# A change to a kernel

A Trainium2 kernel in raw Bass. Each change is traced through the code before it is run; then its result is given, and at the end why.

## The inputs

From the reference program:

~~~python
kernel_name = 'mk_xattn_ffn_d2_seqx_r8_094b08'
~~~

The reference program's inputs, by name, type and shape:

~~~text
x: float32 [4, 512, 128]
ctx_1024: float32 [4, 154, 128]
mask_BxSxS2_if1: int32 [4, 512, 154]
L0_xattn_W_Q: float32 [128, 1024]
L0_xattn_W_K: float32 [128, 1024]
L0_xattn_W_V: float32 [128, 1024]
L0_xattn_W_O: float32 [1024, 128]
L0_xattn_ln_gamma: float32 [128]
L0_xattn_ln_beta: float32 [128]
L0_ffn_sim_matrix: float32 [128, 16]
L0_ffn_gates: float32 [16]
L0_ffn_q_proj: float32 [16, 128, 64]
L0_ffn_k_proj: float32 [16, 128, 64]
L0_ffn_v_proj: float32 [16, 128, 64]
L0_ffn_o_proj: float32 [16, 64, 128]
L1_xattn_W0: float32 [128, 128]
L1_xattn_b0: float32 [128]
L1_xattn_W1: float32 [128, 128]
L1_xattn_b1: float32 [128]
L1_xattn_W2: float32 [128, 128]
L1_xattn_b2: float32 [128]
L1_xattn_W3: float32 [128, 128]
L1_xattn_b3: float32 [128]
L1_ffn_Wr: float32 [8, 128]
L1_ffn_br: float32 [8]
L1_ffn_W1: float32 [8, 512, 128]
L1_ffn_b1: float32 [8, 512]
L1_ffn_W2: float32 [8, 128, 512]
L1_ffn_b2: float32 [8, 128]
L1_ffn_gamma: float32 [128]
L1_ffn_beta: float32 [128]
~~~

## The kernel

This version passes the check below. Parts that the changes do not touch are left out, as marked.

~~~python
from contextlib import ExitStack
import numpy as np
import concourse.bass as bass
from concourse import mybir
ALU = mybir.AluOpType
ACT = mybir.ActivationFunctionType
AX = mybir.AxisListType
F32 = mybir.dt.float32
F32R = mybir.dt.float32r
BF16 = mybir.dt.bfloat16
I32 = mybir.dt.int32
B, S, D, SK = 4, 512, 128, 154
P = 128
NT = S // P
KT = 32
KP = P + KT
TAIL = SK - P
H0, DK0 = 16, 64
NE = 16
DH = 64
H1, DK1 = 16, 8
NG = 4
NX, F = 8, 512
FC = F // P
VZP = P + DK1
VTP = P + 4 * DK1
# ... lines 27 to 30 left out
SCALE1 = float(DK1) ** -0.5
def constants():
# ... lines 33 to 38 left out
    after = i[None, :] > i[:, None]
# ... lines 40 to 45 left out
    band = (r[:, None] // DK1 == np.arange(4)[None, :]).astype(np.float32)
    maxrow = np.zeros((32, 4, KP), np.float32)
# ... lines 48 to 50 left out
    pick8 = np.tile(np.eye(NX, dtype=np.float32), (3, 1))
# ... lines 52 to 55 left out
    for h in range(H1):
        at = 64 + DK1 * h if h < 8 else DK1 * (h - 8)
        vz[:, P * h + at:P * h + at + DK1] = 1
        g, j = divmod(h, 4)
        vzt[32 * j:32 * j + TAIL, P * g + at:P * g + at + DK1] = 1
# ... lines 61 to 65 left out
        self.sem, self.per_batch = sem, per_batch
    def after(self, b, k):
        assert 1 <= k <= self.per_batch
        return b * self.per_batch + k
def program(nc, a, out):
    ctx = ExitStack()
    with ctx:
# ... lines 73 to 76 left out
        def sig(name, per_batch):
            return Signal(sem(name), per_batch)
        duo = [ctx.enter_context(nc.psum_tensor(f"duo{n}", [P, 2, 512], F32)) for n in range(4)]
        bank = [duo[n // 2][:, n % 2] for n in range(8)]
# ... lines 81 to 89 left out
        pick8 = sb("pick8", [3 * NX, NX], BF16)
# ... lines 91 to 100 left out
        w_att = sb("w_att", [P, 4, D])
        b_att = sb("b_att", [P, 4])
        bq = sb("bq", [P, 1])
        bo_rows = sb("bo_rows", [P, D])
        w_r = sb("w_r", [P, NX])
        b_r = sb("b_r", [P, NX])
        w2 = sb("w2", [P, NX * FC, D])
        maxrow = sb("maxrow", [P, 4, KP], BF16)
        w1_hi = sb("w1_hi", [P, NX * F], F32R)
        w1_lo = sb("w1_lo", [P, NX * F], F32R)
        b1 = sb("b1", [P, NX * FC])
        b2_parts = sb("b2_parts", [3 * NX, 3, D], BF16)
# ... lines 113 to 123 left out
        rw4T = sb("rw4T", [3 * NX, S], BF16)
        hid = sb("hid", [P, 3, S])
        rw_b = sb("rw_b", [P, 3, S])
        acc = sb("acc", [P, S])
        ctx_T = sb("ctx_T", [P, KP])
# ... lines 129 to 131 left out
        oT = den_p = hT
# ... lines 133 to 154 left out
        _, cst, wq_T, wk_T = arena(
            ("first_keys", [P, 2 * H0 * KP], F32), ("cst", [P, 40 * P], F32), ("wq_T", [P, H0 // 2, D], F32),
            ("wk_T", [P, H0 // 2, D], F32))
        wv_T, wo_n = (t[:].rearrange("p n c -> p (n c)")[:, 0:H0 // 2 * D].rearrange("p (n c) -> p n c", c=D)
                      for t in (hid, rw_b))
        w1_raw = w2[:].rearrange("p n c -> p (n c)")
        rep_raw = cst[:, 0:4 * P].rearrange("p (n c) -> p n c", n=4)
        pick_raw = cst[0:3 * NE, 4 * P:4 * P + NE]
        pick8_raw = cst[0:3 * NX, 5 * P:5 * P + NX]
        maxrow_raw = cst[96:P, 28 * P:28 * P + 4 * KP].rearrange("p (j k) -> p j k", j=4)
        ones_f = h4_rows[:, 0]
        sim_sq, sim_ss, sim_t, sim_u, sim_r = (h4_rows[:, 1, NE * n:NE * n + NE] for n in range(5))
        b2_rest = h4_rows[0:3 * NX, 2:4]
        b2 = x4_rows[0:3 * NX, 0]
        g_hi, g_lo, sc, top_m = arena(
            ("g_hi", [P, H0 * KP], F32R), ("g_lo", [P, H0 * KP], F32R), ("sc", [P, NG + H0, S], F32),
# ... lines 171 to 181 left out
        _, qf, rz = arena(("folded_keys", [P, 2 * H0 * KP], F32), ("qf", [P, S], F32), ("rz", [P, S], F32))
        _, g_f = arena(("first_scores", [P, 2 * H0 * KP + (NG + 10) * S], F32), ("g_f", [P, 6, 3 * KP], F32))
        _, ks, qs, nm, mask_i, maskT_i, kv_f, k_hi, k_lo = arena(
            ("gated_buffers", [P, 16 * S], F32), ("ks", [P, NG, 4, KP], F32R), ("qs", [P, NG, S], F32R),
            ("nm", [P, NT, NG, 32], F32), ("mask_i", [P, NT, SK], I32), ("maskT_i", [P, 2, S], I32),
            ("kv_f", [P, KP], F32), ("k_hi", [P, KP], F32R), ("k_lo", [P, KP], F32R))
# ... lines 188 to 194 left out
        x_loaded, ctx_loaded, mask_loaded = sig("x_loaded", 16), sig("ctx_loaded", 16), sig("mask_loaded", 16 * 6)
        w2_loaded, out_ready, out_stored = sem("w2_loaded"), sig("out_ready", 1), sig("out_stored", 16)
        set_step, fold_ready, fold_stored, set_ready, set_pe, set_dve = (
            sem(n) for n in ("set_step", "fold_ready", "fold_stored", "set_ready", "set_pe", "set_dve"))
        dve_step, first_step, last_step = (
            sig("dve_step", DVE_STEPS), sig("first_step", FIRST_STEPS), sig("last_step", LAST_STEPS))
        pool_step = sig("pool_step", POOL_STEPS)
        h1_ready, h1T_psum, h1T_hi_ready, h1T_lo_ready = (
            sig("h1_ready", 4), sig("h1T_psum", 1), sig("h1T_hi_ready", 1), sig("h1T_lo_ready", 1))
        h_ready, hT_psum, hT_full, h4T_hi_ready, h4T_lo_ready = (
            sig("h_ready", 12), sig("hT_psum", 3), sig("hT_full", 3), sig("h4T_hi_ready", 1), sig("h4T_lo_ready", 1))
        o_psum, oT_stored, back_psum = sig("o_psum", 2), sig("oT_stored", 2), sig("back_psum", 3)
        x_in_biased, x_rows_biased, x4_biased = (
            sig("x_in_biased", 1), sig("x_rows_biased", 1), sig("x4_biased", 1))
        g_psum, g_stored, g_lo_ready = sig("g_psum", 6), sig("g_stored", 6), sig("g_lo_ready", 6)
        u_psum, u_stored = sig("u_psum", 5), sig("u_stored", 5)
        sc_psum, sc_stored = sig("sc_psum", 20), sig("sc_stored", 20)
        tail_max, tail_turned = sig("tail_max", 2), sig("tail_turned", 2)
        top_t_ready, top_m_ready = sig("top_t_ready", 1), sig("top_m_ready", 1)
        less_dve, less_pool, exp_ready = sig("less_dve", 12), sig("less_pool", 8), sig("exp_ready", 20)
        tail_sum, pool_sum, tail_den = sig("tail_sum", 1), sig("pool_sum", 1), sig("tail_den", 1)
        inv_t_ready, inv_m_ready = sig("inv_t_ready", 1), sig("inv_m_ready", 1)
        attn_dve, attn_pool = sig("attn_dve", 12), sig("attn_pool", 8)
        logit_psum, gate_arg, gate_exp = sig("logit_psum", 2), sig("gate_arg", 2), sig("gate_exp", 2)
        rw_ready, rwT_psum, rwT_stored = sig("rw_ready", 2), sig("rwT_psum", 2), sig("rwT_stored", 2)
        bc_psum, rh_ready, rh_used = sig("bc_psum", 24), sig("rh_ready", 24), sig("rh_used", 23)
        qkv_stored, v_psum, v_stored = (
            sig("qkv_stored", 1), sig("v_psum", 1), sig("v_stored", 1))
        s_psum, s_max, p_exp, p_norm = sig("s_psum", 4), sig("s_max", 4), sig("p_exp", 4), sig("p_norm", 4)
        pT_psum, pT_stored, att_psum, att_stored = (
            sig("pT_psum", 4), sig("pT_stored", 4), sig("att_psum", 1), sig("att_stored", 1))
        mz_ready, k_psum, k_full, k_hi_ready, k_lo_ready = (
            sig("mz_ready", 2), sig("k_psum", 1), sig("k_full", 1), sig("k_hi_ready", 1), sig("k_lo_ready", 1))
        mask_padded, fixed_ready = sig("mask_padded", 1), sig("fixed_ready", 3)
        krep_psum, ks_ready, kst_ready, v8_psum, v8_stored = (
            sig("krep_psum", 4), sig("ks_ready", 4), sig("kst_ready", 1), sig("v8_psum", 1), sig("v8_stored", 1))
        q_psum, qf_ready, count_psum, q_masked, q_hi_ready, q_lo_ready = (
            sig("q_psum", 1), sig("qf_ready", 1), sig("count_psum", 1), sig("q_masked", 1), sig("q_hi_ready", 1),
# ... lines 233 to 239 stand in the diff
        hid_used, ex_added = sig("hid_used", NX * FC), sig("ex_added", NX)
        b2_psum, acc_begun, back4_psum = sig("b2_psum", 1), sig("acc_begun", 1), sig("back4_psum", 1)
        POOL_HEADS = [12, 13, 14, 15]
        DVE_HEADS = [h for h in range(H0) if h not in POOL_HEADS]
        MIXED = [0, 1, 12, 2, 3, 13, 4, 5, 14, 6, 7, 15, 8, 9, 10, 11]
        EARLY_MAX = 3
        FRONT_BANK = [5, 1, 2]
        U_BANK = [2, 1, 3, 2, 1]
        FOLD_HEADS = [0, 1, 8, 9]
        S_BANK, PT_BANK = [1, 2, 3, 1], [0, 2, 3, 0]
        BC_BANK = [0, 1] * (NE // 2) + [0, 2] * (NE // 4)
# ... lines 251 to 256 stand in the diff
            return (FC + 1) * e
        def hidden_item(c):
            return c + c // FC + 1
        def rwT_bank(n, rows_):
            return bank[n].bitcast(BF16)[0:rows_, 0:S]
        def apart(eng):
            eng.sem_inc(passed, 1)
        def one(table, e, n=P):
            return table[:, e:e + 1].to_broadcast([table.shape[0], n])
# ... lines 266 to 274 left out
        def _(sp):
            def load_x(b):
                sp.dma_start(x_in[:], a["x"][b].rearrange("(t p) c -> p t c", p=P)).then_inc(x_loaded.sem, 16)
            def load_ctx(b):
                sp.dma_start(ctx_T[:, 0:SK], a["ctx_T"][b]).then_inc(ctx_loaded.sem, 16)
# ... lines 280 to 294 left out
            for dst, src in ((sim[:], a["sim"]), (gate[:], a["gates"].partition_broadcast(P)),
# ... lines 296 to 299 left out
                             (w_att[:], a["w_att"]), (b_att[:], a["b_att"]), (w_r[:], a["w_r"]),
                             (b_r[:], a["b_r"].partition_broadcast(P)), (b1[:], a["b1"]),
                             (bo_rows[:], a["b3"].partition_broadcast(P)),
                             (b2[0:NX], a["b2"]), (b2[NX:2 * NX], a["b2"]), (b2[2 * NX:3 * NX], a["b2"])):
# ... lines 304 to 313 left out
            def batch(b, more):
# ... lines 315 to 317 left out
                if more:
# ... lines 319 to 321 left out
                    sp.wait_ge(v8_stored.sem, v8_stored.after(b, 1))
                    sp.wait_ge(k_full.sem, k_full.after(b, 1))
# ... lines 324 to 333 left out
            sp.dma_start(w2[:], a["w2"]).then_inc(w2_loaded, 16)
# ... lines 335 to 341 left out
        def _(pool):
            pool.memset(ctx_T[:, SK:KP], 0.0).then_inc(pads_zeroed, 1)
            def batch(b):
                steps = [0]
                def link(ins):
                    steps[0] += 1
                    ins.then_inc(pool_step.sem, 1)
                    pool.wait_ge(pool_step.sem, pool_step.after(b, steps[0]))
# ... lines 350 to 384 left out
                pool.memset(qs[96:P].bitcast(F32), 0.0).then_inc(fixed_ready.sem, 1)
                pool.wait_ge(fixed_ready.sem, fixed_ready.after(b, 2))
                apart(pool)
                pool.tensor_copy(ks[96:P], maxrow[96:P].unsqueeze(1).to_broadcast([32, NG, 4, KP])).then_inc(
# ... lines 389 to 393 left out
                pool.tensor_scalar(mz[:], mask_i[:], 0.0, None, ALU.is_equal).then_inc(mz_ready.sem, 1)
                pool.tensor_scalar(mz_T[:], maskT_i[:], 0.0, None, ALU.is_equal).then_inc(mz_ready.sem, 1)
                pool.tensor_tensor(x_rows[:], x_rows[:], bo_rows[:].unsqueeze(1).to_broadcast([P, NT, D]),
                                   ALU.add).then_inc(x_rows_biased.sem, 1)
                assert steps[0] == POOL_STEPS
# ... lines 399 to 402 left out
            def low_keys(b):
                for n in range(6):
                    k = min(3, H0 - 3 * n)
                    pool.wait_ge(g_stored.sem, g_stored.after(b, n + 1))
                    src = g_f[:, n, 0:KP * k].rearrange("p (h c) -> p h c", c=KP)
                    pool.tensor_tensor(g_main(g_lo, 3 * n, k), src[:, :, 0:P], g_main(g_hi, 3 * n, k), ALU.subtract)
                    pool.tensor_tensor(g_tail(g_lo, 3 * n, k), src[:, :, P:KP], g_tail(g_hi, 3 * n, k),
# ... lines 410 to 414 left out
            for n in range(8):
                w = bass.ts(n, NX * F // 8)
# ... lines 417 to 426 left out
        def _(act):
            def store_folds(n0, n1):
                for n in range(n0, n1):
# ... lines 430 to 432 left out
                    act.activation(dst[:, h:h + 7:2], bank[n].rearrange("p (h c) -> p h c", c=D), ACT.Copy,
                                   scale=scale).then_inc(fold_stored, 1)
            def round_w1():
                act.wait_ge(experts_loaded, 16)
                for n in range(4):
                    w = bass.ts(n, NX * F // 4)
                    act.activation(w1_hi[:, w], w1_raw[:, w], ACT.Copy).then_inc(w1_rounded, 1)
            def expert_items(b, c0, c1):
                for c in range(c0, c1):
                    e, j = divmod(c, FC)
                    if j == 0:
                        act.wait_ge(item_psum.sem, item_psum.after(b, weight_item(e) + 1))
                        if e >= 3:
                            act.wait_ge(ex_added.sem, ex_added.after(b, e - 2))
                        act.activation(rw_b[:, e % 3], bank[4 + weight_item(e) % 2], ACT.Copy).then_inc(
                            item_stored.sem, 1)
                    act.wait_ge(item_psum.sem, item_psum.after(b, hidden_item(c) + 1))
                    if c >= 3:
                        act.wait_ge(hid_used.sem, hid_used.after(b, c - 2))
                    act.activation(hid[:, c % 3], bank[4 + hidden_item(c) % 2], ACT.Relu, bias=b1[:, c:c + 1]).then_inc(
                        item_stored.sem, 1)
            def store_h1T(b):
                act.wait_ge(h1T_psum.sem, h1T_psum.after(b, 1))
                act.activation(hT_hi[:], bank[4], ACT.Copy).then_inc(h1T_hi_ready.sem, 1)
            def store_keys(b, *jobs):
                for n in jobs:
                    k = min(3, H0 - 3 * n)
                    act.wait_ge(g_psum.sem, g_psum.after(b, n + 1))
                    src = bank[FRONT_BANK[n % 3]][:, 0:KP * k]
                    own = src.rearrange("p (h c) -> p h c", c=KP)
                    act.activation(g_main(g_hi, 3 * n, k), own[:, :, 0:P], ACT.Copy)
                    act.activation(g_tail(g_hi, 3 * n, k), own[:, :, P:KP], ACT.Copy)
                    act.activation(g_f[:, n, 0:KP * k], src, ACT.Copy).then_inc(g_stored.sem, 1)
            def store_scores(b, t0, t1):
                for t in range(t0, t1):
                    act.wait_ge(sc_psum.sem, sc_psum.after(b, t + 1))
                    act.activation(sc[:, t], bank[FRONT_BANK[t % 3]], ACT.Copy).then_inc(sc_stored.sem, 1)
            def store_values(b, n0, n1):
                for n in range(n0, n1):
                    act.wait_ge(u_psum.sem, u_psum.after(b, n + 1))
                    dst = u_main[:, 4 * n:4 * n + 4] if n < 4 else u_tail[:]
                    act.activation(dst.rearrange("p h c -> p (h c)"), bank[U_BANK[n]], ACT.Copy).then_inc(u_stored.sem, 1)
            def batch(b, behind=True, more=True):
                def items(c0, c1):
                    if behind:
                        expert_items(b - 1, c0, c1)
                items(0, 2)
                store_values(b, 2, 5)
# ... lines 481 to 486 stand in the diff
                    else:
# ... lines 488 to 495 stand in the diff
                    items(12, 20)
                else:
                    round_w1()
                act.wait_ge(hT_psum.sem, hT_psum.after(b, 1))
                act.activation(hT[:], bank[0], ACT.Copy).then_inc(hT_full.sem, 1)
# ... lines 501 to 509 stand in the diff
                act.activation(v_T[:], bank[3][0:DH], ACT.Copy).then_inc(qkv_stored.sem, 1)
                act.wait_ge(v_psum.sem, v_psum.after(b, 1))
                act.activation(v_dup[:, :, 0], v_bank, ACT.Copy)
                act.activation(v_dup[:, :, 1], v_bank, ACT.Copy).then_inc(v_stored.sem, 1)
                items(26, 27)
                for i in range(NT):
                    n = P * (i + 1)
                    act.wait_ge(s_max.sem, s_max.after(b, i + 1))
                    act.activation(pa[:, i, 0:n], bank[S_BANK[i]][:, 0:n], ACT.Exp, bias=col[:, 0, i:i + 1],
                                   scale=DH ** -0.5, accum_out=col[:, 1, i:i + 1]).then_inc(p_exp.sem, 1)
                items(27, 28)
                for i in range(NT):
                    act.wait_ge(pT_psum.sem, pT_psum.after(b, i + 1))
                    act.activation(p_T[:, 0:i + 1, bass.ts(i, P)],
                                   bank[PT_BANK[i]][:, 0:P * (i + 1)].rearrange("p (j q) -> p j q", q=P),
# ... lines 525 to 551 stand in the diff
                act.wait_ge(fixed_ready.sem, fixed_ready.after(b, 3))
                act.activation(ks_t[:].rearrange("p g (j k) -> p g j k", j=4), ks[:, :, :, P:KP], ACT.Copy).then_inc(
# ... lines 554 to 566 stand in the diff
                        act.wait_ge(pm_used.sem, pm_used.after(b, t - 3))
                    act.activation(pm[:, t % 4], bank[4 + t % 2], ACT.Exp).then_inc(pm_ready.sem, 1)
                if more:
                    store_h1T(b + 1)
                    store_keys(b + 1, 0, 1, 2)
                if more:
                    store_keys(b + 1, 3, 4, 5)
                    store_scores(b + 1, 0, 8)
                act.wait_ge(hT_psum.sem, hT_psum.after(b, 3))
                act.activation(hT[:], bank[0], ACT.Copy).then_inc(hT_full.sem, 1)
                act.activation(h4_hi[:], bank[0], ACT.Copy).then_inc(h4T_hi_ready.sem, 1)
# ... lines 578 to 584 left out
                act.activation(rw4T[:], rwT_bank(3, 3 * NX), ACT.Copy).then_inc(rwT_stored.sem, 1)
# ... lines 586 to 588 left out
                act.activation(acc[:], bank[3], ACT.Copy).then_inc(acc_begun.sem, 1)
# ... lines 590 to 600 left out
            batch(0, behind=False)
# ... lines 602 to 604 left out
            expert_items(B - 1, 0, NX * FC)
        @block.tensor
        def _(pe):
            def folds(n0, n1):
                for n in range(n0, n1):
                    for i in range(4):
# ... lines 611 to 613 left out
                        mm = pe.matmul(bank[n][:, bass.ts(i, P)], l[q, h // 2], r[q, h // 2], start=True, stop=True)
                    mm.then_inc(fold_ready, 1)
            def turn_in(h, dst, done=hT_psum):
                for i in range(NT):
                    mm = pe.transpose(dst[:, bass.ts(i, P)], h[:, i], ident)
                mm.then_inc(done.sem, 1)
            def turn_back(src, dst, done):
                for i in range(NT):
                    mm = pe.transpose(dst[:, bass.ts(i, P)], src[:, bass.ts(i, P)], ident)
                mm.then_inc(done.sem, 1)
# ... lines 624 to 627 left out
            def logits(dst, w, n):
                for i in range(NT):
                    mm = pe.matmul(dst[:, n * i:n * i + n], hT[:, bass.ts(i, P)], w, start=True, stop=True)
                mm.then_inc(logit_psum.sem, 1)
            def turn_weights(b, k, n, dst_rw):
                pe.wait_ge(rw_ready.sem, rw_ready.after(b, k))
                apart(pe)
                for i in range(NT):
                    mm = pe.transpose(dst_rw[:, bass.ts(i, P)], rw_parts[:, i, 0:3 * n], ident_b[:])
                mm.then_inc(rwT_psum.sem, 1)
            def expert_weights(b, e):
                i = weight_item(e)
                if i >= 2:
                    pe.wait_ge(item_stored.sem, item_stored.after(b, i - 1))
                pe.matmul(bank[4 + i % 2], one(pick8, e), rw4T[:], start=True, stop=True).then_inc(item_psum.sem, 1)
            def layer1(b, c):
                if c % FC == 0:
                    expert_weights(b, c // FC)
                i = hidden_item(c)
                if i >= 2:
# ... lines 648 to 662 stand in the diff
                turn_in(h_rows, bank[4], h1T_psum)
            def folded_keys(b, *jobs):
                for n in jobs:
                    if n == 0:
                        pe.wait_ge(ctx_loaded.sem, ctx_loaded.after(b, 16))
                    if n >= 3:
                        pe.wait_ge(g_stored.sem, g_stored.after(b, n - 2))
                    for i in range(min(3, H0 - 3 * n)):
                        mm = pe.matmul(bank[FRONT_BANK[n % 3]][:, KP * i:KP * i + KP], mq[:, 3 * n + i], ctx_T[:],
                                       start=True, stop=True)
                    mm.then_inc(g_psum.sem, 1)
# ... lines 674 to 685 left out
            def folded_values(b, n0, n1):
                for n in range(n0, n1):
# ... lines 688 to 690 left out
                    elif n == 2:
# ... lines 692 to 694 left out
                    if n < 4:
                        mm = pe.matmul(dst, ctx_T[:, 0:P], mo[:, 4 * n:4 * n + 4].rearrange("p h c -> p (h c)"),
                                       start=True, stop=True)
                    else:
                        for j in range(4):
                            mm = pe.matmul(dst[32 * j:32 * j + 32].rearrange("p (g c) -> p g c", g=NG),
                                           ctx_T[:, P:KP], mo[:].rearrange("p (g j) c -> p j g c", j=4)[:, j],
                                           start=True, stop=True, tile_position=(0, 32 * j))
                    mm.then_inc(u_psum.sem, 1)
# ... lines 704 to 706 left out
            def batch(b, behind=True, more=True):
                def steps(c0, c1):
                    if behind:
                        expert_steps(b - 1, c0, c1)
                pe.wait_ge(sc_stored.sem, sc_stored.after(b, NG + H0))
                if behind:
# ... lines 713 to 715 left out
                steps(0, 4)
                pe.wait_ge(tail_sum.sem, tail_sum.after(b, 1))
                pe.wait_ge(u_stored.sem, u_stored.after(b, 5))
                pe.matmul(bank[1], same, top_t[:], start=True, stop=True).then_inc(tail_den.sem, 1)
                steps(4, 11)
                for n, h in enumerate(MIXED):
                    if h in POOL_HEADS:
                        pe.wait_ge(attn_pool.sem, attn_pool.after(b, POOL_HEADS.index(h) + 1))
                    else:
                        pe.wait_ge(attn_dve.sem, attn_dve.after(b, DVE_HEADS.index(h) + 1))
                    pe.matmul(bank[0], u_main[:, h], sc[:, NG + h], start=(n == 0), stop=False)
                for g in range(NG):
# ... lines 728 to 742 stand in the diff
                def spread_pair(n):
                    m = NE + n
                    pe.matmul(bank[BC_BANK[m]][0:DH], one(pick, 2 * n, DH), rwT[:], start=True, stop=True)
                    pe.matmul(bank[BC_BANK[m]][DH:P], one(pick, 2 * n + 1, DH), rwT[:], start=True,
# ... lines 747 to 752 stand in the diff
                    mm = pe.matmul(bank[3][0:DH], v_w[:, e], rh[:, e % 3], start=(e == 0), stop=(e == NE - 1))
# ... lines 754 to 760 stand in the diff
                    mm = pe.transpose(v_bank[:, i], v_T[:, bass.ts(i, P)], ident[0:DH, 0:DH])
                mm.then_inc(v_psum.sem, 1)
                for i in range(NT):
                    if i == 3:
                        pe.wait_ge(p_exp.sem, p_exp.after(b, 1))
                    dst = bank[S_BANK[i]]
                    pe.matmul(dst[:, 0:P * (i + 1)], q_T[:, bass.ts(i, P)], k_T[:, 0:P * (i + 1)], start=True,
                              stop=False)
                    pe.matmul(dst[:, bass.ts(i, P)], ident_b[:], causal_b[:], start=False, stop=True).then_inc(
                        s_psum.sem, 1)
                pe.wait_ge(v_stored.sem, v_stored.after(b, 1))
                steps(25, 26)
                for i in range(NT):
                    pe.wait_ge(p_norm.sem, p_norm.after(b, i + 1))
                    if i == 3:
                        pe.wait_ge(pT_stored.sem, pT_stored.after(b, 1))
                    for j in range(i + 1):
                        mm = pe.transpose(bank[PT_BANK[i]][:, bass.ts(j, P)], pa[:, i, bass.ts(j, P)], ident)
                    mm.then_inc(pT_psum.sem, 1)
                pe.wait_ge(pT_stored.sem, pT_stored.after(b, 4))
                for j in range(NT):
                    mm = pe.matmul(bank[1][:, P * j:S], v_dup[:, j].rearrange("p a d -> p (a d)"),
                                   p_T[:, j, P * j:S], start=(j == 0), stop=(j == NT - 1))
# ... lines 784 to 789 stand in the diff
                    if n < NE // 2 - 1:
                        mm.then_inc(rh_used.sem, 1)
                    else:
# ... lines 793 to 807 stand in the diff
                    pe.matmul(dst, rep[q, 0], k_hi[q], start=True, stop=False)
# ... lines 809 to 820 stand in the diff
                pe.matmul(bank[1], w_att[:, 0], hT[:], start=True, stop=True).then_inc(q_psum.sem, 1)
# ... lines 822 to 834 stand in the diff
                        n = NG * i + g
                        if n >= 2:
                            pe.wait_ge(smax_used.sem, smax_used.after(b, n - 1))
                        for w in range(2):
                            dst = duo[n % 2][:, w, 0:2 * SK].rearrange("p (j k) -> p j k", j=2)
                            pe.matmul(dst, qs[0:96, g, bass.ts(i, P)], ks[0:96, g, 2 * w:2 * w + 2, 0:SK], start=True,
                                      stop=False)
# ... lines 842 to 856 stand in the diff
                    pe.matmul(bank[4 + t % 2], keys, qs[:, g], start=True, stop=False)
                    pe.matmul(bank[4 + t % 2], neg_b[:], mz_T[:, int(j is None)], start=False, stop=True).then_inc(
                        st_psum.sem, 1)
                scores_T(0)
                scores_T(1)
                if behind:
                    pe.wait_ge(ex_added.sem, ex_added.after(b - 1, NX - 1))
                for t, (g, j) in enumerate(ST_TILES):
                    pe.wait_ge(pm_ready.sem, pm_ready.after(b, t + 1))
                    w = vz_t[:, P * g:P * g + P] if j is None else vz[:, P * (4 * g + j):P * (4 * g + j) + P]
                    mm = pe.matmul(bank[6 + g // 2], w, pm[:, t % 4], start=(t % 10 == 0), stop=(t % 10 == 9))
                    mm.then_inc(pm_used.sem, 1)
                    if t + 2 < NG + H1:
                        scores_T(t + 2)
                    if t == 4 and behind:
                        pe.wait_ge(ex_added.sem, ex_added.after(b - 1, NX))
# ... lines 873 to 877 left out
                for i in range(NT):
                    mm = pe.matmul(bank[3][:, bass.ts(i, D)], qf[:, bass.ts(i, P)], w_att[:, 3], start=True, stop=True)
                mm.then_inc(back_psum.sem, 1)
# ... lines 881 to 888 left out
                logits(bank[3], w_r[:], NX)
# ... lines 890 to 895 left out
                turn_weights(b, 2, NX, rwT_bank(3, 3 * NX))
# ... lines 897 to 899 left out
                for n in range(3):
                    mm = pe.matmul(bank[3], b2_parts[:, n], rw4T[:], start=(n == 0), stop=(n == 2))
                mm.then_inc(b2_psum.sem, 1)
# ... lines 903 to 916 left out
            pe.matmul(bank[7][:, 0:D], b_att[:, 2:3].to_broadcast([P, P]), w_att[:, 3], start=True, stop=True).then_inc(
# ... lines 918 to 930 left out
            batch(0, behind=False)
# ... lines 932 to 938 left out
            expert_steps(B - 1, 0, NX * FC)
            pe.wait_ge(ex_added.sem, ex_added.after(B - 1, NX))
            turn_back(acc, bank[1], back4_psum)
        @block.vector
        def _(dve):
# ... lines 944 to 951 left out
            def set_link(ins):
                done[0] += 1
                ins.then_inc(set_step, 1)
# ... lines 955 to 967 left out
            def split_b2():
                dve.wait_ge(direct_loaded, 16 * 15)
                dve.tensor_scalar(bq[:], b_att[:, 0:1], SCALE1, None, ALU.mult)
# ... lines 971 to 989 left out
            def moments(src, link):
                for t in range(NT):
                    ins = dve.bn_stats(stats[:, t], src[:, t])
                link(ins)
                apart(dve)
                for t in range(NT):
                    ins = dve.bn_aggr(mv[:, t], stats[:, t])
                link(ins)
# ... lines 998 to 1005 left out
            def post_norm(y, gamma, rest, dst, link):
                moments(y, link)
                for t in range(NT):
                    ins = dve.scalar_tensor_tensor(y[:, t], y[:, t], mv[:, t, 0:1], gamma, ALU.subtract, ALU.mult)
                link(ins)
                for t in range(NT):
                    ins = dve.scalar_tensor_tensor(dst[:, t], y[:, t], ny[:, t:t + 1], rest[:, t], ALU.mult, ALU.add)
                return ins
            def first_chain(b, done):
                count = [done]
                def link(ins):
                    count[0] += 1
                    ins.then_inc(first_step.sem, 1)
# ... lines 1019 to 1043 left out
            def add_expert(b, e):
                if e == 0:
                    dve.wait_ge(acc_begun.sem, acc_begun.after(b, 1))
                dve.wait_ge(item_stored.sem, item_stored.after(b, weight_item(e) + 1))
                dve.wait_ge(hid_used.sem, hid_used.after(b, FC * (e + 1)))
                dve.tensor_tensor(rw_b[:, e % 3], bank[6 + e % 2], rw_b[:, e % 3], ALU.mult).then_inc(last_step.sem, 1)
                dve.wait_ge(last_step.sem, last_step.after(b, e + 1))
                dve.tensor_tensor(acc[:], acc[:], rw_b[:, e % 3], ALU.add).then_inc(ex_added.sem, 1)
                dve.wait_ge(ex_added.sem, ex_added.after(b, e + 1))
            def last_norm(b):
                count = [NX]
                def link(ins):
                    count[0] += 1
                    ins.then_inc(last_step.sem, 1)
# ... lines 1058 to 1063 left out
            def batch(b, behind=True, more=True):
                steps = [0]
                def link(ins):
                    steps[0] += 1
                    ins.then_inc(dve_step.sem, 1)
                    dve.wait_ge(dve_step.sem, dve_step.after(b, steps[0]))
                def add_experts(*experts):
                    if behind:
                        for e in experts:
                            add_expert(b - 1, e)
# ... lines 1074 to 1092 left out
                for h in range(EARLY_MAX, H0):
                    dve.wait_ge(sc_stored.sem, sc_stored.after(b, NG + h + 1))
                    ins = dve.tensor_tensor(top_m[:], top_m[:], sc[:, NG + h], ALU.max)
                    if h < H0 - 1:
                        link(ins)
                    else:
                        ins.then_inc(top_m_ready.sem, 1)
# ... lines 1100 to 1104 left out
                add_experts(0)
# ... lines 1106 to 1126 left out
                add_experts(1)
# ... lines 1128 to 1131 left out
                add_experts(2)
                normalise(x_rows, h_rows, link, h_ready, h_ready.after(b, 4))
                add_experts(3)
# ... lines 1135 to 1158 left out
                add_experts(4, 5)
# ... lines 1160 to 1179 left out
                row_norm(0)
                row_max(3)
                for i in range(1, NT):
                    row_norm(i)
                dve.wait_ge(att_stored.sem, att_stored.after(b, 1))
                for n in range(NE // 2):
                    weigh(NE + n, a_T[:])
                dve.wait_ge(k_hi_ready.sem, k_hi_ready.after(b, 1))
                dve.tensor_tensor(k_lo[:], kv_f[:], k_hi[:], ALU.subtract).then_inc(k_lo_ready.sem, 1)
# ... lines 1189 to 1195 stand in the diff
                    dve.tensor_tensor(ks[0:96, g], src.unsqueeze(1).to_broadcast([96, 4, KP]),
                                      band[0:96].unsqueeze(2).to_broadcast([96, 4, KP]), ALU.mult).then_inc(
                                          ks_ready.sem, 1)
                dve.wait_ge(qf_ready.sem, qf_ready.after(b, 1))
                dve.wait_ge(count_psum.sem, count_psum.after(b, 1))
# ... lines 1201 to 1206 stand in the diff
                    dve.tensor_reduce(mx[:, i, 4 * g:4 * g + 4].rearrange("p (w j) -> p w j", w=2),
                                      duo[n % 2][:, :, 0:2 * SK].rearrange("p w (j k) -> p w j k", j=2),
                                      AX.X, ALU.max).then_inc(smax_used.sem, 1)
                dve.wait_ge(smax_used.sem, smax_used.after(b, NT * NG))
                dve.wait_ge(fixed_ready.sem, fixed_ready.after(b, 3))
                m4 = mx[:].rearrange("p t (g j) -> p t g j", g=NG)
                link(dve.tensor_scalar(nm[:].bitcast(F32R)[:, :, :, 0:4], m4, -1.0, None, ALU.mult))
                dve.scalar_tensor_tensor(nm[:, :, :, 4:8], m4, -1.0, nm[:, :, :, 0:4], ALU.mult,
                                         ALU.subtract).then_inc(nm_ready.sem, 1)
                add_experts(7)
                if behind:
# ... lines 1218 to 1228 left out
                if behind:
# ... lines 1230 to 1239 left out
                link(dve.tensor_tensor(lg[:, :, 0:NX], bank[3][:, 0:NT * NX].rearrange("p (t e) -> p t e", e=NX),
                                       over_tiles(b_r[:], NX), ALU.add))
                best_two(NX)
# ... lines 1243 to 1249 left out
                dve.tensor_tensor(s1[:, :, 0:NX], s1[:, :, 0:NX], over_tokens(col[:, 3], NX), ALU.mult)
                link(dve.tensor_tensor(s2[:, :, 0:NX], s2[:, :, 0:NX], over_tokens(col[:, 2], NX), ALU.mult))
                link(dve.tensor_tensor(rw[:, :, 0:NX], s1[:, :, 0:NX], s2[:, :, 0:NX], ALU.add))
                split_weights(NX)
                assert steps[0] == DVE_STEPS, steps
# ... lines 1255 to 1261 left out
            batch(0, behind=False)
# ... lines 1263 to 1265 left out
            for e in range(NX):
                add_expert(B - 1, e)
            last_norm(B - 1)
_SHAPES = ["x", "ctx_T", "mask", "mask_T", "wq_T", "wk_T", "wv_T", "wo", "gamma0", "beta0", "sim", "gates", "q_proj",
           "k_proj", "v_proj", "o_proj", "w_att", "b_att", "w_r", "b_r", "w1", "b1", "w2", "b2", "gamma1", "beta1"]
def kernel(x, ctx_1024, mask_BxSxS2_if1, L0_xattn_W_Q, L0_xattn_W_K, L0_xattn_W_V, L0_xattn_W_O, L0_xattn_ln_gamma,
# ... lines 1272 to 1276 left out
    arrays = {
        "x": x,
        "ctx_T": ctx_1024.transpose(0, 2, 1),
# ... lines 1280 to 1285 left out
        "w_att": np.stack([np.asarray(w).T for w in (L1_xattn_W0, L1_xattn_W1, L1_xattn_W2, L1_xattn_W3)], 1),
        "b_att": np.stack([np.asarray(w) for w in (L1_xattn_b0, L1_xattn_b1, L1_xattn_b2, L1_xattn_b3)], 1),
        "w_r": L1_ffn_Wr.T, "b_r": L1_ffn_br,
        "w1": L1_ffn_W1.transpose(2, 0, 1).reshape(D, NX * F),
        "b1": L1_ffn_b1.reshape(NX * FC, P).T,
        "w2": L1_ffn_W2.transpose(0, 2, 1).reshape(NX * FC, P, D).transpose(1, 0, 2),
# ... lines 1292 to 1296 left out
    for name, value in arrays.items():
# ... lines 1298 to 1305 left out
~~~

## The check

Each version is built for the chip and then run in the instruction-level simulator with its race detector on. The run must end, and the outputs must be finite and agree with the reference within bounds. A version can fail by a data race, a semaphore race, a deadlock, NaN or inf, wrong values, a read of memory that it has not written, or a refusal by the build. The simulator fills memory that was never written with NaN and refuses most reads of bytes that still belong to an earlier tile.

## Change 1, to the kernel above

~~~diff
--- before.py
+++ after.py
@@ -233,7 +233,7 @@
             sig("q_lo_ready", 1))
         qrep_psum, qs_ready, smax_psum, smax_used = (
             sig("qrep_psum", 4), sig("qs_ready", 4), sig("smax_psum", 16), sig("smax_used", 16))
-        nm_ready, nmT_psum, nm_stored = sig("nm_ready", 1), sig("nmT_psum", 1), sig("nm_stored", 1)
+        nm_ready, nmT_psum, nm_stored = sig("nm_ready", 1), sig("nmT_psum", 1), sig("nm_stored", NG)
         st_psum, pm_ready, pm_used = sig("st_psum", 20), sig("pm_ready", 20), sig("pm_used", 20)
         pv_normed = sig("pv_normed", 1)
         item_psum, item_stored = sig("item_psum", NX + NX * FC), sig("item_stored", NX + NX * FC)
@@ -251,6 +251,7 @@
         KREP_BANK = [2, 0, 1, 3]
         ST_TILES = [(0, None), (1, None)] + [(h // 4, h % 4) for h in range(8)] + \
             [(2, None), (3, None)] + [(h // 4, h % 4) for h in range(8, H1)]
+        v8_bank = bank[7][:, 2 * P:4 * P]
         v_bank = bank[0][:, 0:NT * DH].rearrange("p (i d) -> p i d", d=DH)
         vzt_own = vz_t[:].rearrange("p (g c) -> p g c", c=VTP)
         def weight_item(e):
@@ -481,6 +482,7 @@
                 for g in range(NG):
                     act.wait_ge(less_pool.sem, less_pool.after(b, g + 1))
                     act.activation(sc[:, g], sc[:, g], ACT.Exp).then_inc(exp_ready.sem, 1)
+                items(2, 4)
                 for n, h in enumerate(MIXED):
                     if h in POOL_HEADS:
                         act.wait_ge(less_pool.sem, less_pool.after(b, NG + POOL_HEADS.index(h) + 1))
@@ -488,8 +490,8 @@
                         act.wait_ge(less_dve.sem, less_dve.after(b, DVE_HEADS.index(h) + 1))
                     act.activation(sc[:, NG + h], sc[:, NG + h], ACT.Exp).then_inc(exp_ready.sem, 1)
                     if n % 3 == 2:
-                        items(2 + n // 3, 3 + n // 3)
-                items(7, 12)
+                        items(4 + n // 3, 5 + n // 3)
+                items(9, 12)
                 act.wait_ge(o_psum.sem, o_psum.after(b, 1))
                 act.activation(oT[:], bank[0], ACT.Copy).then_inc(oT_stored.sem, 1)
                 if behind:
@@ -501,9 +503,10 @@
                 items(20, 23)
                 act.wait_ge(gate_arg.sem, gate_arg.after(b, 1))
                 act.activation(gated[:], gated[:], ACT.Exp).then_inc(gate_exp.sem, 1)
-                items(23, 26)
+                items(23, 25)
                 act.wait_ge(rwT_psum.sem, rwT_psum.after(b, 1))
                 act.activation(rwT[:], rwT_bank(2, 3 * NE), ACT.Copy).then_inc(rwT_stored.sem, 1)
+                items(25, 26)
                 act.wait_ge(rh_used.sem, rh_used.after(b, NE))
                 act.activation(q_T[:], bank[2][0:DH], ACT.Copy)
                 act.activation(k_T[:], bank[2][DH:P], ACT.Copy)
@@ -525,27 +528,26 @@
                                    ACT.Copy).then_inc(pT_stored.sem, 1)
                 act.wait_ge(att_psum.sem, att_psum.after(b, 1))
                 act.activation(a_T[:], bank[1], ACT.Copy).then_inc(att_stored.sem, 1)
-                act.wait_ge(o_psum.sem, o_psum.after(b, 2))
-                act.activation(oT[:], bank[3], ACT.Copy).then_inc(oT_stored.sem, 1)
                 act.wait_ge(k_psum.sem, k_psum.after(b, 1))
-                act.activation(kv_f[:], bank[2][:, 0:KP], ACT.Identity, bias=b_att[:, 1:2]).then_inc(k_full.sem, 1)
+                act.activation(kv_f[:], bank[7][:, 0:KP], ACT.Identity, bias=b_att[:, 1:2]).then_inc(k_full.sem, 1)
                 act.wait_ge(k_full.sem, k_full.after(b, 1))
                 act.activation(k_hi[:], kv_f[:], ACT.Copy).then_inc(k_hi_ready.sem, 1)
                 if not behind:
                     act.wait_ge(vz_loaded, 32)
                 act.wait_ge(v8_psum.sem, v8_psum.after(b, 1))
                 act.activation(vz[:].rearrange("p (h c) -> p h c", c=VZP)[:, :, 0:DK1],
-                               bank[0][:, 0:P].rearrange("p (h d) -> p h d", d=DK1), ACT.Copy)
+                               v8_bank[:, 0:P].rearrange("p (h d) -> p h d", d=DK1), ACT.Copy)
                 for j in range(4):
                     q = slice(32 * j, 32 * j + 32)
                     ins = act.activation(vzt_own[q, :, DK1 * j:DK1 * j + DK1],
-                                         bank[0][q, P:2 * P].rearrange("p (g c) -> p g c", g=NG)[
+                                         v8_bank[q, P:2 * P].rearrange("p (g c) -> p g c", g=NG)[
                                              :, :, DK1 * j:DK1 * j + DK1], ACT.Copy)
                 ins.then_inc(v8_stored.sem, 1)
+                act.wait_ge(o_psum.sem, o_psum.after(b, 2))
+                act.activation(oT[:], bank[3], ACT.Copy).then_inc(oT_stored.sem, 1)
                 items(28, 31)
                 act.wait_ge(hT_psum.sem, hT_psum.after(b, 2))
                 act.activation(hT[:], bank[3], ACT.Copy).then_inc(hT_full.sem, 1)
-                items(31, 32)
                 act.wait_ge(q_psum.sem, q_psum.after(b, 1))
                 act.activation(qf[:], bank[1], ACT.Identity, bias=bq[:], scale=SCALE1).then_inc(qf_ready.sem, 1)
                 act.wait_ge(ks_ready.sem, ks_ready.after(b, 4))
@@ -554,13 +556,13 @@
                     kst_ready.sem, 1)
                 act.wait_ge(q_masked.sem, q_masked.after(b, 1))
                 act.activation(q_hi[:], qm[:], ACT.Copy).then_inc(q_hi_ready.sem, 1)
+                items(31, 32)
                 for g in range(NG):
                     act.wait_ge(qrep_psum.sem, qrep_psum.after(b, g + 1))
                     act.activation(qs[0:96, g], bank[g][0:96], ACT.Copy).then_inc(qs_ready.sem, 1)
                 act.wait_ge(nmT_psum.sem, nmT_psum.after(b, 1))
                 for g in range(NG):
-                    ins = act.activation(qs[96:104, g], bank[0][32 * g:32 * g + 8], ACT.Copy)
-                ins.then_inc(nm_stored.sem, 1)
+                    act.activation(qs[96:104, g], bank[0][32 * g:32 * g + 8], ACT.Copy).then_inc(nm_stored.sem, 1)
                 for t in range(NG + H1):
                     act.wait_ge(st_psum.sem, st_psum.after(b, t + 1))
                     if t >= 4:
@@ -648,15 +650,19 @@
                     pe.wait_ge(item_stored.sem, item_stored.after(b, i - 1))
                 w = bass.ts(c, P)
                 split3(bank[4 + i % 2], w1_hi[:, w], w1_lo[:, w], h4_hi[:], h4_lo[:]).then_inc(item_psum.sem, 1)
+            def layer2(b, c):
+                e, j = divmod(c, FC)
+                if j == 0 and e >= 2:
+                    pe.wait_ge(ex_added.sem, ex_added.after(b, e - 1))
+                pe.wait_ge(item_stored.sem, item_stored.after(b, hidden_item(c) + 1))
+                pe.matmul(bank[6 + e % 2], w2[:, c], hid[:, c % 3], start=(j == 0), stop=(j == FC - 1)).then_inc(
+                    hid_used.sem, 1)
             def expert_steps(b, c0, c1):
-                for c in range(c0, c1):
-                    e, j = divmod(c, FC)
-                    if j == 0 and e >= 2:
-                        pe.wait_ge(ex_added.sem, ex_added.after(b, e - 1))
-                    pe.wait_ge(item_stored.sem, item_stored.after(b, hidden_item(c) + 1))
-                    pe.matmul(bank[6 + e % 2], w2[:, c], hid[:, c % 3], start=(j == 0), stop=(j == FC - 1)).then_inc(
-                        hid_used.sem, 1)
-                    if c + 2 < NX * FC:
+                for half in range(int(2 * c0), int(2 * c1)):
+                    c = half // 2
+                    if half % 2 == 0:
+                        layer2(b, c)
+                    elif c + 2 < NX * FC:
                         layer1(b, c + 2)
             def turn_h1(b):
                 pe.wait_ge(h1_ready.sem, h1_ready.after(b, 4))
@@ -728,15 +734,18 @@
                     pe.wait_ge(attn_pool.sem, attn_pool.after(b, len(POOL_HEADS) + g + 1))
                     mm = pe.matmul(bank[0], u_tail[:, g], sc[:, g], start=False, stop=(g == NG - 1))
                 mm.then_inc(o_psum.sem, 1)
+                steps(11, 11.5)
                 pe.wait_ge(oT_stored.sem, oT_stored.after(b, 1))
                 turn_back(oT, bank[2], back_psum)
-                steps(11, 18)
+                steps(11.5, 18)
                 pe.wait_ge(h_ready.sem, h_ready.after(b, 4))
                 turn_in(h_rows, bank[0])
+                steps(18, 18.5)
                 pe.wait_ge(hT_full.sem, hT_full.after(b, 1))
                 logits(bank[1], sim_n[:], NE)
-                steps(18, 24)
+                steps(18.5, 23.5)
                 turn_weights(b, 1, NE, rwT_bank(2, 3 * NE))
+                steps(23.5, 24)
                 pe.wait_ge(rwT_stored.sem, rwT_stored.after(b, 1))
                 def spread(table, n):
                     pe.matmul(bank[BC_BANK[n]], table, rwT[:], start=True, stop=True).then_inc(bc_psum.sem, 1)
@@ -747,6 +756,7 @@
                               stop=True).then_inc(bc_psum.sem, 1)
                 spread(one(pick, 0), 0)
                 spread(one(pick, 1), 1)
+                steps(24, 24.5)
                 for e in range(NE):
                     pe.wait_ge(rh_ready.sem, rh_ready.after(b, e + 1))
                     pe.matmul(bank[2], qk_w[:, e], rh[:, e % 3], start=(e == 0), stop=(e == NE - 1))
@@ -754,7 +764,7 @@
                     mm.then_inc(rh_used.sem, 1)
                     if e + 2 < NE:
                         spread(one(pick, e + 2), e + 2)
-                steps(24, 25)
+                steps(24.5, 25)
                 pe.wait_ge(qkv_stored.sem, qkv_stored.after(b, 1))
                 apart(pe)
                 for i in range(NT):
@@ -784,6 +794,14 @@
                 mm.then_inc(att_psum.sem, 1)
                 spread_pair(0)
                 spread_pair(1)
+                if behind:
+                    pe.wait_ge(ex_added.sem, ex_added.after(b - 1, 6))
+                pe.matmul(bank[7][:, 0:KP], w_att[:, 1], ctx_T[:], start=True, stop=True).then_inc(k_psum.sem, 1)
+                pe.matmul(v8_bank[:, 0:P], ctx_T[:, 0:P], w_att[:, 2], start=True, stop=True)
+                for j in range(4):
+                    mm = pe.matmul(v8_bank[32 * j:32 * j + 32, P:2 * P], ctx_T[:, P:KP], w_att[:, 2], start=True,
+                                   stop=True, tile_position=(0, 32 * j))
+                mm.then_inc(v8_psum.sem, 1)
                 for n in range(NE // 2):
                     pe.wait_ge(rh_ready.sem, rh_ready.after(b, NE + n + 1))
                     mm = pe.matmul(bank[3], o_w[:, n], rh[:, (NE + n) % 3], start=(n == 0), stop=(n == NE // 2 - 1))
@@ -793,15 +811,11 @@
                         mm.then_inc(o_psum.sem, 1)
                     if n + 2 < NE // 2:
                         spread_pair(n + 2)
-                pe.matmul(bank[2][:, 0:KP], w_att[:, 1], ctx_T[:], start=True, stop=True).then_inc(k_psum.sem, 1)
-                pe.matmul(bank[0][:, 0:P], ctx_T[:, 0:P], w_att[:, 2], start=True, stop=True)
-                for j in range(4):
-                    mm = pe.matmul(bank[0][32 * j:32 * j + 32, P:2 * P], ctx_T[:, P:KP], w_att[:, 2], start=True,
-                                   stop=True, tile_position=(0, 32 * j))
-                mm.then_inc(v8_psum.sem, 1)
+                steps(26, 26.5)
                 pe.wait_ge(oT_stored.sem, oT_stored.after(b, 2))
                 turn_back(oT, bank[1], back_psum)
-                steps(26, 29)
+                pe.wait_ge(v8_stored.sem, v8_stored.after(b, 1))
+                steps(26.5, 29.5)
                 def keys(g):
                     q = slice(32 * g, 32 * g + 32)
                     dst = bank[KREP_BANK[g]][:, 0:KP]
@@ -809,12 +823,10 @@
                     pe.matmul(dst, rep[q, 1], k_lo[q], start=False, stop=True).then_inc(krep_psum.sem, 1)
                 pe.wait_ge(k_lo_ready.sem, k_lo_ready.after(b, 1))
                 keys(0)
-                pe.wait_ge(v8_stored.sem, v8_stored.after(b, 1))
                 keys(1)
                 pe.wait_ge(h_ready.sem, h_ready.after(b, 8))
                 turn_in(h_rows, bank[3])
                 keys(2)
-                steps(29, 30)
                 pe.wait_ge(hT_full.sem, hT_full.after(b, 2))
                 keys(3)
                 pe.wait_ge(ks_ready.sem, ks_ready.after(b, 3))
@@ -822,13 +834,14 @@
                 pe.wait_ge(mz_ready.sem, mz_ready.after(b, 2))
                 pe.matmul(bank[2], ones_b[:], mz_T[:, 0], start=True, stop=False)
                 pe.matmul(bank[2], ones_b[0:32], mz_T[0:32, 1], start=False, stop=True).then_inc(count_psum.sem, 1)
-                steps(30, 31)
+                steps(29.5, 30)
                 pe.wait_ge(q_lo_ready.sem, q_lo_ready.after(b, 1))
                 pe.wait_ge(v8_stored.sem, v8_stored.after(b, 1))
                 for g in range(NG):
                     q = slice(32 * g, 32 * g + 32)
                     pe.matmul(bank[g], rep[q, 2], q_hi[q], start=True, stop=False)
                     pe.matmul(bank[g], rep[q, 3], q_lo[q], start=False, stop=True).then_inc(qrep_psum.sem, 1)
+                steps(30, 31)
                 pe.wait_ge(qs_ready.sem, qs_ready.after(b, 4))
                 for i in range(NT):
                     for g in range(NG):
@@ -842,15 +855,16 @@
                             mm = pe.matmul(dst, neg_b[:], mz[:, i].unsqueeze(1).to_broadcast([P, 2, SK]),
                                            start=False, stop=True)
                         mm.then_inc(smax_psum.sem, 1)
-                steps(31, 32)
+                        if n == 7:
+                            steps(31, 32)
                 pe.wait_ge(fixed_ready.sem, fixed_ready.after(b, 3))
                 pe.wait_ge(nm_ready.sem, nm_ready.after(b, 1))
                 for i in range(NT):
                     mm = pe.transpose(bank[0][:, bass.ts(i, P)], nm[:, i].rearrange("p g c -> p (g c)"), ident)
                 mm.then_inc(nmT_psum.sem, 1)
-                pe.wait_ge(nm_stored.sem, nm_stored.after(b, 1))
                 def scores_T(t):
                     g, j = ST_TILES[t]
+                    pe.wait_ge(nm_stored.sem, nm_stored.after(b, g + 1))
                     if t >= 2:
                         pe.wait_ge(pm_ready.sem, pm_ready.after(b, t - 1))
                     keys = ks_t[:, g] if j is None else ks[:, g, j, 0:P]
@@ -1189,7 +1203,6 @@
                 dve.wait_ge(back_psum.sem, back_psum.after(b, 2))
                 link(dve.tensor_tensor(x_rows[:], x_rows[:], rows(bank[1]), ALU.add))
                 normalise(x_rows, h_rows, link, h_ready, h_ready.after(b, 8))
-                add_experts(6)
                 for g in range(NG):
                     dve.wait_ge(krep_psum.sem, krep_psum.after(b, g + 1))
                     src = bank[KREP_BANK[g]][0:96, 0:KP]
@@ -1201,6 +1214,7 @@
                 dve.scalar_tensor_tensor(qm[:], bank[2], KP - 0.5, qf[:], ALU.is_lt, ALU.mult).then_inc(q_masked.sem, 1)
                 dve.wait_ge(q_hi_ready.sem, q_hi_ready.after(b, 1))
                 dve.tensor_tensor(q_lo[:], qm[:], q_hi[:], ALU.subtract).then_inc(q_lo_ready.sem, 1)
+                add_experts(6)
                 for n in range(NT * NG):
                     i, g = divmod(n, NG)
                     dve.wait_ge(smax_psum.sem, smax_psum.after(b, n + 1))
~~~

### Trace

1. The hunks, in order.
 - `nm_stored` grows from 1 to NG counts per batch.
 - A new view `v8_bank = bank[7][:, 2 * P:4 * P]`.
 - ACT: `items` moved: (2,4) ahead of the head exps, then 4..8 inside the loop, (9,12), (23,25), (25,26), and (31,32) later.
 - ACT: key and value reads now come from bank 7, and the second `oT` copy moves behind `v8_stored`.
 - ACT: `nm_stored` is incremented per g.
 - PE: `expert_steps` counts halves (`layer2`, then `layer1`), and the split points move.
 - PE: key and value matmuls move ahead of the `o_w` loop, from banks 2 and 0 to bank 7, behind `ex_added` 6; the `v8_stored` wait moves.
 - PE: `steps(31, 32)` runs at n == 7; `scores_T` waits on `nm_stored` per g.
 - DVE: `add_experts(6)` moves behind `q_lo`.

2. `nm_stored`: are the counts consistent? ACT adds 1 per g, 4 per batch, and `sig("nm_stored", NG)` gives targets 4b+1 to 4b+4. `scores_T(0)` waits for 4b+1, `scores_T(1)` for 4b+2, and the last (g = 3) for 4b+4. The writes to `qs[96:104, g]` are separate instructions on a strict FIFO engine, each with its own completion increment. Each tile reads only `qs[:, g]`, so the weaker first wait covers its bytes.

3. Half steps: is any c lost? `steps(11, 11.5)` is half 22, `layer2(11)`; `steps(11.5, 18)` starts at half 23, `layer1(13)`. The printed splits 18.5, 23.5, 24.5, 26.5 and 29.5 all join end to end, and 31 to 32 runs once at n = 7. Half 63 gives c + 2 = 33, which `elif c + 2 < NX * FC` drops. Order within each c is the old one.

4. ACT items against PE, early part. The loop yields items 4, 5, 6, 7, 8 at n = 2, 5, 8, 11, 14, then (9,12), so none is skipped. `items(2, 4)` needs `layer1(2)` and `layer1(3)`, emitted by c = 0 and 1 in `steps(0, 4)`. In the same call `layer1(5)` is item 7 and waits for 6 stored items; the sixth is the weight row of expert 1, stored at c = 4 after n = 2. The exps up to there wait on `less_dve` and `less_pool`, and DVE's `add_expert(0)` needs only `layer2(3)`, which precedes `layer1(5)`. No cycle appears here.

5. Middle part. `items(23, 25)` needs `layer1(24)`, half 45, inside `steps(18.5, 23.5)`, before `turn_weights`. `items(25, 26)` needs half 47, issued after `turn_weights`, and ACT takes it after storing `rwT`. That ordering is consistent.

6. Is `steps(24, 24.5)` safe ahead of the `rh` loop? `layer2(24)` has e = 6, j = 0 and waits for `ex_added.after(b, 5)`, hence for DVE's expert 4. DVE does `add_experts(4, 5)` somewhere around its first `weigh` calls. If those calls precede it, DVE would want the third spread while PE waits for expert 4, which would be a cycle. The lines deciding this, 1135 to 1158 and 1160 to 1179, are left out; the question stays open and is not counted as a fault.

7. Late part. `items(28, 31)` needs `layer1(30)`, half 57, inside `steps(26.5, 29.5)`. `items(31, 32)` needs `layer1(31)`, half 59, issued in `steps(29.5, 30)` before the `q_lo_ready` wait, and ACT gives `q_hi_ready` first. Expert 6 finishes with `layer2(27)`, so DVE's later `add_experts(6)` meets `hid_used` 28. `layer2(31)` at n = 7 needs item 31 stored, which is before `qs_ready`. Expert 7 is added after the smax loop, as before. No wait here points backwards.

8. Is bank 7 free for the keys? Steps done so far reach c = 25, so odd experts 1, 3 and 5 have used bank 7. `pe.wait_ge(ex_added.sem, ex_added.after(b - 1, 6))` covers expert 5's read. Expert 6 uses bank 6. Expert 7 starts at c = 28, after the `v8_stored` wait ahead of `steps(26.5, 29.5)`. For b = 0 the earlier set-up use of bank 7 has its reader on left-out lines.

9. Columns and bits. Keys take 0:160 of bank 7; `v8_bank` covers 256:512, with the main values in 256:384 and the tails in 384:512. There is no byte overlap. Each later `start=True` clears written bits only, and the key group is already complete, so its data survive.

10. Who reads bank 7 while it is being written? PE issues, back to back:
 `pe.matmul(bank[7][:, 0:KP], w_att[:, 1], ctx_T[:], start=True, stop=True).then_inc(k_psum.sem, 1)`
 `pe.matmul(v8_bank[:, 0:P], ctx_T[:, 0:P], w_att[:, 2], start=True, stop=True)`
 followed by four tail matmuls into quadrants 0 to 3 of columns 384:512. No wait stands between them. ACT does `act.wait_ge(k_psum.sem, k_psum.after(b, 1))`, then `act.activation(kv_f[:], bank[7][:, 0:KP], ACT.Identity, ...)`. `k_psum` fires when the key matmul ends, exactly when the value matmuls proceed. ACT's 128-partition read of bank 7 therefore runs beside PE writes to the same bank and all four quadrants.

11. Does something else order the two? ACT's preceding wait is `att_psum`, signalled before the spreads, and ACT looks at `v8_psum` only after the `kv_f` read. PE's next wait on ACT output of this chain is `oT_stored`, far behind the value matmuls. The two are unordered in both directions. The Trainium skill's PSUM page states that a TensorE write and a ScalarE read in one bank and quadrant collide even at disjoint columns, that hardware raises an error instead of stalling, and that readers mostly get wrong data. In the old text keys used bank 2 and values bank 0, so the same early signal was harmless. The conflict arises in every batch, 0 included.

12. Are the later readers safe? The value copies wait on `v8_psum`, which sits on the last of those matmuls, and PE next touches bank 7 after `v8_stored`. `keys(1)` into bank 0 no longer meets value data there. The moved second `oT` copy still waits for `o_psum` 2 and precedes `turn_back` through `oT_stored` 2.

13. Weighing: the possible cycle of step 6 hangs on unseen lines. The bank 7 conflict is printed in full, needs no unseen line and is met in batch 0, where the half steps do not run. The forecast is a PSUM bank conflict between the value matmuls and the ACT key read.

Verdict before the run: it fails with a data race (chance of passing: 15 in 100).

### Result

The version failed with a data race.

~~~text
PsumBankConflict: PSUM bank conflict (core 0): Activation READ(duo3) and the earlier PE WRITE(duo3) both use PSUM bank 7, partitions 0-31, and nothing orders them: the earlier instruction is PE instruction #241 and engine Activation is only synchronized with PE instructions through #240.
Prior Instruction I-2291 :  PE Matmult out=[dt.float32@duo3_set+768:[[1024, 128], [1, 128]]] in=[dt.float32@w_att_set+256:[[512, 128], [1, 128]], dt.float32@ctx_T_set:[[160, 128], [1, 128]]] start_tensor_calc=True stop_tensor_calc=True tile_size=(128, 128) tile_position=(0, 0) 
Current Instruction I-658 : ACT Activation wait:S[k_psum]>=1 out=[dt.float32@kv_f_set:[[160, 128], [1, 160]]] in=[dt.float32@duo3_set+512:[[1024, 128], [1, 160]], dt.float32@b_att_set+1:[[4, 128], [1, 1]], 1, 0] func=ActivationFunctionType.Identity  update:S[k_full]++1
~~~

## Trying a fix

Step 10 found this fault. Activation I-658, reading `duo3` at +512 behind `k_psum`, is synchronized only through PE #240; value matmul I-2291, writing +768, is #241. The `kv_f` read must wait for `v8_psum`, whose increment sits on the last value matmul; `v8_stored` already guards later bank 7 writes.

~~~diff
--- before.py
+++ after.py
@@ -530,4 +530,5 @@
                 act.activation(a_T[:], bank[1], ACT.Copy).then_inc(att_stored.sem, 1)
                 act.wait_ge(k_psum.sem, k_psum.after(b, 1))
+                act.wait_ge(v8_psum.sem, v8_psum.after(b, 1))
                 act.activation(kv_f[:], bank[7][:, 0:KP], ACT.Identity, bias=b_att[:, 1:2]).then_inc(k_full.sem, 1)
                 act.wait_ge(k_full.sem, k_full.after(b, 1))
~~~

The last tail matmul completes after every other value matmul, so its increment orders all five before the `kv_f` read. PE needs nothing from Activation between the key matmul and that increment, so the wait adds no cycle, and no count changes. What remains open is the possible cycle of step 6 and the earlier writes to `kv_f`, `vz` and `vz_t`, whose sharing of memory rests partly on left-out lines. Passing is the likelier outcome. Chance of passing: 82 in 100.

The patched version passed the check.

The run confirms that no race, deadlock or wrong value remains under the check; the patched version was not run on a chip. The patch cures the fault. It gives up the overlap of the `kv_f` copy with the value matmuls, and leaves the later `v8_psum` wait redundant. A PE wait for `k_full` before the value matmuls could also order the two. The possible cycle and the memory sharing named in the forecast did not show.

## Why change 1 failed

The deciding rule, in the message and on the Trainium skill's PSUM page, is that accesses of different engines must be ordered per bank and quadrant, whichever columns they touch.

A chip could be harmed too: that page gives a collision error and mostly wrong data for such a pair. Whether the two accesses overlap in time on a chip was not tested.

The trace in hindsight. Step 10 decided it, by putting the early key signal beside the unguarded value matmuls; step 11 closed off any other ordering, and step 9 showed that overlapping bytes were not the issue. These three steps hold.

Step 6 rested on left-out lines and stayed open; step 8 left the set-up reader of bank 7 unseen. The patched version keeps `steps(24, 24.5)` and the bank 7 placement and passes, so the check found neither a cycle nor a set-up conflict. Step 11's remark about every batch follows from the repeated code; the failing run itself showed batch 0 only.

To carry over. When results that had separate PSUM banks are packed into one bank, check that every matmul into the same bank and quadrants is ordered either before or after each other engine's read, even where the columns are disjoint. The reader can wait for the last of the matmuls issued before it, or PE can hold the later matmuls until the read has completed.
